# A change to a kernel

A Trainium2 kernel in raw Bass. Each change is traced through the code before it is run; then its result is given, and at the end why.

## The inputs

From the reference program:

~~~python
kernel_name = 'mk_seq_postln_d1_jaxref_r8_8e675a'
~~~

The reference program's inputs, by name, type and shape:

~~~text
L0_attn_x: float32 [4, 512, 256]
L0_attn_Wq: float32 [256, 256]
L0_attn_bq: float32 [256]
L0_attn_Wk: float32 [256, 256]
L0_attn_bk: float32 [256]
L0_attn_Wv: float32 [256, 256]
L0_attn_bv: float32 [256]
L0_attn_Wo: float32 [256, 256]
L0_attn_bo: float32 [256]
L0_ffn_w_gate: float32 [256, 8]
L0_ffn_w_gate_up: float32 [8, 256, 256]
L0_ffn_w_down: float32 [8, 128, 256]
L0_ffn_w_sh_gate_up: float32 [256, 1024]
L0_ffn_w_sh_down: float32 [512, 256]
~~~

## The kernel

This version passes the check below. Parts that the changes do not touch are left out, as marked.

~~~python
from contextlib import ExitStack
import numpy as np
import concourse.bass as bass
from concourse import mybir
F32 = mybir.dt.float32
F32R = mybir.dt.float32r
BF16 = mybir.dt.bfloat16
I32 = mybir.dt.int32
U32 = mybir.dt.uint32
ALU = mybir.AluOpType
ACT = mybir.ActivationFunctionType
AX = mybir.AxisListType
P = 128
NB, SEQ, D = 4, 512, 256
KD = D // P
NH, DH = 16, 16
HB = P // DH
NE, TOPK, IM, IS = 8, 2, 128, 512
CS = IS // P
TB = SEQ // P
T = NB * TB
TOK = NB * SEQ
NT = -(-((TOK * TOPK + NE * (P - 1)) // P) // 4) * 4
REG = TOK + P
SPARE = NE * REG
EPS_ATT, EPS_LN = 1e-6, 1e-5
AW = KD * 2 * D + KD * D + KD * D
WKV, WQ, WO = 0, KD * 2 * D, KD * 2 * D + KD * D
SH_GU = 0
SH_DN = SH_GU + KD * 2 * IS
EX = SH_DN + CS * D
EX_W = KD * 2 * IM + D
FW = EX + NE * EX_W
CHUNK = 512
NCH = FW // CHUNK
TAG = 2
HEAT = 12
DT = D + TAG + 1
UNIT = 2
EARLY_B = 3
LAST_ACT = 1
RING = 4
WORDS = NT // RING + 1
WORD_TILES = RING + 2
NTW = (WORDS + 1) * RING
E_BITS = (NE - 1).bit_length()
C_ID, C_BLK = 0, P
C_HEAD = C_BLK + P
C_DEC = C_HEAD + HB
C_EPS = C_DEC + TB
C_IOTA = C_EPS + TB
C_TRI = C_IOTA + NE
C_TILE = C_TRI + P
C_TOK = C_TILE + NTW
C_FILL = C_TOK + T
NC_ = C_FILL + TAG
RSQRT_MAGIC = 0x5F3759DF
def build(nc, xT, x, watt, batt, bq, wffn, wgate, consts, out):
    x_scat = nc.dram_tensor("x_slots", [SPARE + P, DT], F32).ap()
    y_scat = nc.dram_tensor("y_pairs", [2 * TOK, D], F32).ap()
    ctx = ExitStack()
    with ctx:
        def sb(name, shape, dt=F32):
            return ctx.enter_context(nc.sbuf_tensor(name, shape, dt))
        def sem(name):
            return ctx.enter_context(nc.semaphore(name))
# ... lines 67 to 74 left out
        wa_hi = sb("wa_hi", [P, AW], F32R)
# ... lines 76 to 79 left out
        xt_raw = sb("xt_raw", [P, 2, KD, SEQ])
        xt_hi = sb("xt_hi", [P, 2, KD, SEQ], F32R)
# ... lines 82 to 87 left out
        kvm = sb("kvm", [P, KD, P + HB])
# ... lines 89 to 123 left out
        fill = sb("fill", [P, DT])
        sg, hf = xt_raw[:, 0], xt_raw[:, 1]
        hh_hi = xt_hi[:, :, :, :].rearrange("p a k n -> p (a k) n")
        hh_lo = xt_lo[:, :, :, :].rearrange("p a k n -> p (a k) n")
        def hh_home(b):
            if b < NB - 2:
                return hh_hi, hh_lo
            if b == NB - 2:
                return (o[:, :].rearrange("p (c n) -> p c n", c=CS) for o in (wa_hi, wa_lo))
            return (o[:, 0:2, :, :].rearrange("p a k n -> p (a k) n") for o in (x1t_hi, x1t_lo))
        xg = o_sb
# ... lines 135 to 138 left out
        eh = q_t[:, 1, 0:2 * IM].rearrange("p (a n) -> p a n", a=2)
        def homes(o):
            return o.rearrange("p (n i j d) -> p n i j d", n=1, i=UNIT, j=TOPK, d=D)
        def flat(o, dims):
            return o.rearrange(f"p {dims} -> p ({dims})")
        free = [homes(flat(k_sb[:, :, :], "t d")), homes(flat(v_sb[:, :, :, :], "t k n")[:, 0:TB * D]),
                homes(flat(stage[:, :, :], "a n")), homes(flat(x1_t[:, :, :], "k n")),
                homes(flat(q_t[:, :, :], "k n")), homes(flat(o_sb[:, :, :], "t d")[:, 0:TB * D])]
        free += [homes(flat(xt_hi[:, n, :, :].bitcast(F32), "k n")) for n in range(2)]
        n_pair = len(free)
        pair = [free[n % n_pair][:, 0] for n in range(T // UNIT)]
        ident = cst[:, C_ID:C_ID + P]
        blk = cst[:, C_BLK:C_BLK + P]
        headm = cst[:, C_HEAD:C_HEAD + HB]
        bank = [ctx.enter_context(nc.psum_tensor(f"bank{i}", [P, 512], F32)) for i in range(8)]
        lg_bank = bank[7][:, 0:TB * NE]
        def shared_sum(b, t):
            return bank[((5, 6), (4, 7))[b % 2][t // 2]][:, (t % 2) * D:(t % 2 + 1) * D]
        def ranks_bank(b):
            return bank[5 if b == NB - 2 else 4]
        def x1t_bank(b, m):
            return bank[(4, 7)[m]] if b == NB - 1 else bank[2 + m]
        names = """
            heat_ready b_cleared ones_ready bf_ready bias_in bias_ready cst_in small_in
            watt_in0 watt_in0b watt_in1 watt_in2 kvw_split qw_split ow_split
# ... lines 164 to 175 left out
        S = {n: sem(n) for n in names}
# ... lines 177 to 179 left out
        xt_in = [S["xt_in0"], S["xt_in1"]]
# ... lines 181 to 201 left out
        def _(sp):
            def load_xt(b):
                sp.dma_start(xt_raw[:, b % 2], xT[b].rearrange("p (k n) -> p k n", k=KD)).then_inc(xt_in[b % 2], 16)
            def load_res(b):
                sp.dma_start(x1[:, b * TB:(b + 1) * TB, 0:D], x[b].rearrange("(t p) d -> p t d", p=P)
                             ).then_inc(S[f"res_in{b}"], 16)
            for k in range(KD):
                w = slice(WKV + k * 2 * D, WKV + (k + 1) * 2 * D)
                sp.dma_start(wa_raw[:, w], watt[:, w]).then_inc(S["watt_in0" if k == 0 else "watt_in0b"], 16)
            sp.dma_start(cst[:, :], consts).then_inc(S["cst_in"], 16)
            sp.dma_start(wa_raw[:, WQ:WO], watt[:, WQ:WO]).then_inc(S["watt_in1"], 16)
            sp.dma_start(bq_sb[:, :], bq).then_inc(S["small_in"], 16)
            sp.dma_start(wg_sb[:, :, :], wgate).then_inc(S["small_in"], 16)
            load_xt(1)
            sp.dma_start(wa_raw[:, WO:AW], watt[:, WO:AW]).then_inc(S["watt_in2"], 16)
            load_res(0)
            load_res(1)
            def load_chunk(i):
                if i >= 2:
                    sp.wait_ge(S["wf_split"], 2 * (i - 1))
                sp.dma_start(stage[:, i % 2, :], wffn[:, i * CHUNK:(i + 1) * CHUNK]).then_inc(stage_in[i % 2], 16)
            for i in range(NCH):
                if i == 3:
                    sp.wait_ge(S["fill_made"], 1)
                    sp.dma_start(x_scat[SPARE:SPARE + P, :], fill[:, :]).then_inc(S["spare_in"], 16)
                if i == 6:
                    sp.wait_ge(S["ow_split"], 2)
                    sp.wait_ge(S["kv_mm"], TB // 2)
                    load_res(2)
                    load_res(3)
                if i in (2, 6):
                    b = 2 if i == 2 else 3
                    sp.wait_ge(S["xhi_ready"], b - 1)
                    sp.wait_ge(S["xlo_ready"], b - 1)
                    sp.wait_ge(S["kv_mm"], TB // 2)
                    load_xt(b)
                load_chunk(i)
            sp.wait_ge(S["pads_out"], 1)
            for e in range(NE):
                pad = sp.value_load(pad_row[0:1, e:e + 1], min_val=0, max_val=SPARE - P)
                sp.dma_start(x_scat[bass.ds(pad, P), :], fill[:, :]).then_inc(S["pads_in"], 16)
            for b in range(NB):
                sp.wait_ge(S[f"scattered{b}"], 16 * TOPK * TB)
            sp.wait_ge(S["pads_in"], 16 * NE)
            sp.wait_ge(S["spare_in"], 16)
            sp.wait_ge(S["rows_out"], 1)
            def load_tile(j, u):
# ... lines 249 to 275 left out
        def _(pe):
# ... lines 277 to 281 left out
            def proj_kv(b, t):
                i = b * TB + t
                if t == 0 and b >= 1:
                    pe.wait_ge(S["xhi_ready"], b + 1)
                    pe.wait_ge(S["xlo_ready"], b + 1)
                if i >= 2:
                    pe.wait_ge(S["kv_out"], i - 1)
                o = bank[t % 2][:, :]
                for k in range(KD):
                    c = slice(t * P, (t + 1) * P)
                    w = slice(WKV + k * 2 * D, WKV + (k + 1) * 2 * D)
                    split3(o, xt_hi[:, b % 2, k, c], xt_lo[:, b % 2, k, c], wa_hi[:, w], wa_lo[:, w], k == 0, False)
                mm(o, one_f[:, :], b_row[:, 0:2 * D], start=False, stop=True).then_inc(S["kv_mm"], 1)
            def proj_q(b, ms=range(KD)):
                if b == 0:
                    pe.wait_ge(S["qw_split"], 2)
                for m in ms:
                    if b >= 1:
                        pe.wait_ge(S["q_out"], KD * (b - 1) + m + 1)
                    if b >= 3:
                        pe.wait_ge(S["x1f_out"], KD * (b - 3) + m + 1)
                    o = bank[2 + m][:, :]
                    for k in range(KD):
                        w = slice(WQ + k * D + m * P, WQ + k * D + (m + 1) * P)
                        last = split3(o, wa_hi[:, w], wa_lo[:, w], xt_hi[:, b % 2, k, :], xt_lo[:, b % 2, k, :],
                                      k == 0, k == KD - 1)
                    last.then_inc(S["q_mm"], 1)
            def k_t_v(b):
                pe.wait_ge(S["kv_out"], TB * (b + 1))
                if b >= 1:
                    pe.wait_ge(S["ot_hi_out"], KD * (b - 1) + 1)
                    pe.wait_ge(S["ot_lo_out"], KD * (b - 1) + 1)
                for m in range(KD):
# ... lines 315 to 319 left out
            def attend(b, ts):
                pe.wait_ge(S["kvm_out"], b + 1)
                pe.wait_ge(S["q_out"], KD * (b + 1))
                for t in ts:
                    if t >= 2:
                        pe.wait_ge(S["o_out"], TB * b + t - 1)
                    elif b >= 1:
                        pe.wait_ge(S["r_out"], TB * b)
                    o = bank[5 + t % 2]
                    for m in range(KD):
                        last = mm(o[:, m * (P + HB):(m + 1) * (P + HB)], q_t[:, m, t * P:(t + 1) * P], kvm[:, m, :],
                                  start=True, stop=True)
                    last.then_inc(S["num_mm"], 1)
            def o_transposed(b):
                if b >= 1:
                    pe.wait_ge(S["ot_lo_out"], KD * b)
                if b >= 2:
                    pe.wait_ge(S["lg_out"], 1 if b == 2 else 3)
                    pe.wait_ge(S["base_out"], b - 1)
                for t in range(TB):
                    pe.wait_ge(S["o_out"], TB * b + t + 1)
                    for m in range(KD):
                        last = nc.tensor.transpose(bank[(4, 7)[m]][:, t * P:(t + 1) * P],
                                                   o_sb[:, t, m * P:(m + 1) * P], ident)
                last.then_inc(S["ot_mm"], 1)
            def proj_o(b):
                pe.wait_ge(S["ot_hi_out"], KD * (b + 1))
                pe.wait_ge(S["ot_lo_out"], KD * (b + 1))
                if b == 0:
                    pe.wait_ge(S["ow_split"], 2)
                for t in range(TB):
                    if t >= 2:
                        pe.wait_ge(S["r_out"], TB * b + t - 1)
                    o = bank[5 + t % 2][:, 0:D]
                    mm(o, one_f[:, :], b_row[:, 2 * D:3 * D], start=True, stop=False)
                    for k in range(KD):
                        c = slice(t * P, (t + 1) * P)
                        w = slice(WO + k * D, WO + (k + 1) * D)
                        last = split3(o, ot_hi[:, k, c], ot_lo[:, k, c], wa_hi[:, w], wa_lo[:, w], False, k == KD - 1)
                    last.then_inc(S["y_mm"], 1)
            def x1_transposed(b):
                pe.wait_ge(S["x1_out"], TB * (b + 1))
                if b < NB - 2:
                    pe.wait_ge(S["q_out"], KD * (b + 3))
                for t in range(TB):
                    for m in range(KD):
                        last = nc.tensor.transpose(x1t_bank(b, m)[:, t * P:(t + 1) * P],
                                                   x1[:, b * TB + t, m * P:(m + 1) * P], ident)
                last.then_inc(S["x1t_mm"], 1)
            def router(b):
                pe.wait_ge(S["x1f_out"], KD * (b + 1))
                pe.wait_ge(S["ot_lo_out"], KD * (NB if b == NB - 1 else min(b + 2, NB - 1)))
                if b >= 1:
                    pe.wait_ge(S["lg_out"], b)
                for t in range(TB):
                    for k in range(KD):
                        last = mm(lg_bank[:, t * NE:(t + 1) * NE], x1_t[:, k, t * P:(t + 1) * P], wg_sb[:, k, :],
                                  start=(k == 0), stop=(k == KD - 1))
                last.then_inc(S["lg_mm"], 1)
            def ranks(b):
                pe.wait_ge(S["hot_out"], b + 1)
                if b == NB - 2:
                    pe.wait_ge(S["r_out"], T)
                elif b == NB - 1:
                    pe.wait_ge(S["x1f_out"], KD * NB)
                o = ranks_bank(b)[:, 0:(TB + 1) * NE]
                h = hot_m[:, b * TB * NE:(b + 1) * TB * NE]
                mm(o[:, 0:TB * NE], tri[:, :], h, start=True, stop=False, skip_group_check=True)
                for s in range(1, TB + 1):
                    last = mm(o[:, s * NE:], ones[:, :], h[:, 0:(TB + 1 - s) * NE], start=False, stop=(s == TB),
                              skip_group_check=True)
                last.then_inc(S["rank_mm"], 1)
            def shared_gu(b, c, part=None):
                i = b * CS + c
                if c == 0:
                    pe.wait_ge(S["x1hi_out"], KD * (b + 1))
                    pe.wait_ge(S["x1lo_out"], KD * (b + 1))
                if i >= 2:
                    pe.wait_ge(S["sh_out"], i - 1)
                elif i == 1:
                    pe.wait_ge(S["x1f_out"], KD * (NB - 1))
                for g in range(2) if part is None else (part,):
                    o = bank[2 * (i % 2) + g][:, :]
                    for k in range(KD):
                        w = slice(SH_GU + k * 2 * IS + g * IS + c * P, SH_GU + k * 2 * IS + g * IS + (c + 1) * P)
                        last = split3(o, wf_hi[:, w], wf_lo[:, w], x1t_hi[:, b, k, :], x1t_lo[:, b, k, :],
                                      k == 0, k == KD - 1)
                if part != 0:
                    last.then_inc(S["sgu_mm"], 1)
# ... lines 409 to 447 left out
            for b in range(NB):
                more = b + 1 < NB
                k_t_v(b)
                if more:
                    proj_kv(b + 1, 0)
                    proj_kv(b + 1, 1)
                    attend(b, range(0, 2))
                    if b >= 2:
                        ranks(b - 2)
                    proj_kv(b + 1, 2)
                    proj_kv(b + 1, 3)
                    attend(b, range(2, TB))
                    proj_q(b + 1, [0])
                    if b == 0:
                        o_transposed(b)
                        proj_q(b + 1, [1])
                    else:
                        proj_q(b + 1, [1])
                        o_transposed(b)
                        x1_transposed(b - 1)
                    proj_o(b)
                else:
                    pe.wait_ge(S["kv_out"], T)
                    pe.wait_ge(S["wf_split"], 2 * (EX // CHUNK))
                    shared_gu(0, 0)
                    attend(b, range(0, 2))
                    x1_transposed(b - 1)
                    attend(b, range(2, TB))
                    ranks(b - 2)
                    shared_gu(0, 1)
                    router(b - 1)
                    o_transposed(b)
                    shared_gu(0, 2)
                    proj_o(b)
                if 1 <= b < NB - 1:
                    router(b - 1)
            shared_gu(0, 3)
            ranks(NB - 2)
            shared_gu(1, 0)
            x1_transposed(NB - 1)
            shared_gu(1, 1, part=0)
            router(NB - 1)
            shared_gu(1, 1, part=1)
            pe.wait_ge(S["base_out"], NB - 1)
            shared_dn(0)
            ranks(NB - 1)
            shared_gu(1, 2)
            shared_gu(1, 3)
            shared_gu(2, 0)
            shared_gu(2, 1)
# ... lines 498 to 565 left out
        def _(act):
            copy, activation = nc.scalar.copy, nc.scalar.activation
            HS = SEQ // 2
            def load_half(h, into):
                act.dma_start(xt_raw[:, 0, :, h * HS:(h + 1) * HS],
                              xT[0].rearrange("p (k n) -> p k n", k=KD)[:, :, h * HS:(h + 1) * HS]).then_inc(into, 16)
            load_half(0, S["xt_half_in"])
            act.wait_ge(S["b_cleared"], 2)
            act.dma_start(b_raw[0:1, :], batt).then_inc(S["bias_in"], 16)
            act.dma_start(b_raw[32:33, :], batt).then_inc(S["bias_in"], 16)
            load_half(1, xt_in[0])
            copy(warm[:, 1:2], warm[:, 0:1])
            def split_x_hi(b):
                act.wait_ge(xt_in[b % 2], 16 * (b // 2 + 1))
                if b >= 2:
                    act.wait_ge(S["q_mm"], KD * (b - 1))
                for k in range(KD):
                    last = copy(xt_hi[:, b % 2, k, :], xt_raw[:, b % 2, k, :])
                last.then_inc(S["xhi_ready"], 1)
            def kv_out(b, t):
                act.wait_ge(S["kv_mm"], b * TB + t + 1)
                if b >= 1 and t == 0:
                    act.wait_ge(S["kvp_mm"], b)
                o = bank[t % 2]
                activation(k_sb[:, t, :], o[:, 0:D], ACT.Relu, scale=cst[:, C_DEC + t:C_DEC + t + 1])
                copy(v_sb[:, t, :, 0:P], o[:, D:2 * D].rearrange("p (k n) -> p k n", k=KD)).then_inc(S["kv_out"], 1)
            def q_out(b, ms=range(KD)):
                for m in ms:
                    act.wait_ge(S["q_mm"], KD * b + m + 1)
                    if b >= 1:
                        act.wait_ge(S["num_mm"], TB * b)
                    activation(q_t[:, m, :], bank[2 + m][:, :], ACT.Relu, bias=bq_sb[:, m:m + 1]).then_inc(S["q_out"], 1)
            def ot_hi_out(b):
                act.wait_ge(S["ot_mm"], b + 1)
                if b >= 1:
                    act.wait_ge(S["y_mm"], TB * b)
                for m in range(KD):
                    copy(ot_hi[:, m, :], bank[(4, 7)[m]][:, :]).then_inc(S["ot_hi_out"], 1)
            def x1_apply(b):
                if b == NB - 1:
                    act.wait_ge(S["nw_last_out"], 1)
                else:
                    act.wait_ge(S["nw_out"], b + 1)
                for t in range(TB):
                    r = x1[:, b * TB + t, 0:D]
                    activation(r, r, ACT.Identity, scale=nw[:, b, 1, t:t + 1], bias=nw[:, b, 3, t:t + 1]
                               ).then_inc(S["x1_out"], 1)
            def x1f_out(b):
                act.wait_ge(S["x1t_mm"], b + 1)
                if b >= 1:
                    act.wait_ge(S["lg_mm"], b)
                    act.wait_ge(S["x1lo_out"], KD * b)
                for m in range(KD):
                    copy(x1_t[:, m, :], x1t_bank(b, m)[:, :]).then_inc(S["x1f_out"], 1)
                act.wait_ge(S["x1f_out"], KD * (b + 1))
                for m in range(KD):
                    copy(x1t_hi[:, b, m, :], x1_t[:, m, :]).then_inc(S["x1hi_out"], 1)
            def weight_tags(b):
                ts = slice(b * TB, (b + 1) * TB)
                act.wait_ge(S["gap_out"], b + 1)
                activation(gaps[:, 1, ts], gaps[:, 0, ts], ACT.Tanh, scale=0.5).then_inc(S["tanh_out"], 1)
                act.wait_ge(S["tanh_out"], b + 1)
                activation(x1[:, ts, DT - 1], gaps[:, 1, ts], ACT.Identity, scale=0.5, bias=half[:, 0:1]
                           ).then_inc(S["wtag_out"], 1)
            def shared_sg(b, c):
                i = b * CS + c
                act.wait_ge(S["sgu_mm"], i + 1)
                if i >= 2:
                    act.wait_ge(S["sh_out"], i - 1)
                activation(sg[:, i % 2, :], bank[2 * (i % 2)][:, :], ACT.Silu).then_inc(S["sg_out"], 1)
            def shared_hh(b, c):
                i = b * CS + c
                act.wait_ge(S["sh_out"], i + 1)
                if c == 0 and b == 1:
                    act.wait_ge(S["sdn_mm"], 2)
                if c == 0 and b == NB - 2:
                    act.wait_ge(S["y_mm"], T)
                hi, _ = hh_home(b)
                copy(hi[:, c, :], hf[:, i % 2, :]).then_inc(S["shh_out"], 1)
            for h, (loaded, done) in enumerate(((S["xt_half_in"], S["xhi_half_out"]), (xt_in[0], S["xhi_ready"]))):
                n = slice(h * SEQ // 2, (h + 1) * SEQ // 2)
                act.wait_ge(loaded, 16)
                copy(xt_hi[:, 0, :, n], xt_raw[:, 0, :, n]).then_inc(done, 1)
            act.wait_ge(S["cst_in"], 16)
            for t in range(TB):
                kv_out(0, t)
            split_x_hi(1)
            act.wait_ge(S["small_in"], 32)
            q_out(0)
            for b in range(NB - 1):
                for t in range(TB):
                    kv_out(b + 1, t)
                if b >= 1:
                    x1_apply(b - 1)
                if b + 2 < NB:
                    split_x_hi(b + 2)
                if b == 0:
                    q_out(b + 1, [0])
                    ot_hi_out(b)
                    q_out(b + 1, [1])
                else:
                    q_out(b + 1)
                    if b == 2:
                        act.wait_ge(S["half_ready"], 1)
                        weight_tags(0)
                    ot_hi_out(b)
                if b >= 1:
                    x1f_out(b - 1)
            x1_apply(NB - 2)
            act.wait_ge(S["q_mm"], KD * NB)
            act.wait_ge(S["xlo_ready"], NB)
            shared_sg(0, 0)
            x1f_out(NB - 2)
            weight_tags(1)
            shared_sg(0, 1)
            shared_hh(0, 0)
            ot_hi_out(NB - 1)
            shared_hh(0, 1)
            weight_tags(2)
            shared_sg(0, 2)
            shared_hh(0, 2)
            x1_apply(NB - 1)
            shared_sg(0, 3)
            x1f_out(NB - 1)
            shared_hh(0, 3)
            shared_sg(1, 0)
            weight_tags(3)
            shared_sg(1, 1)
            shared_hh(1, 0)
            shared_hh(1, 1)
            for c in (2, 3):
                shared_sg(1, c)
                shared_hh(1, c)
            for c in range(CS):
                shared_sg(2, c)
                shared_hh(2, c)
# ... lines 702 to 772 left out
        def _(dve):
# ... lines 774 to 818 left out
            def kvm_out(b):
                dve.wait_ge(S["kvp_mm"], b + 1)
                if b >= 1:
                    dve.wait_ge(S["num_mm"], TB * b)
                for m in range(KD):
                    o = bank[4][:, m * (P + 1):(m + 1) * (P + 1)]
                    v.tensor_tensor(kvm[:, m, 0:P], o[:, 0:P], blk, ALU.mult)
                    last = v.tensor_scalar(kvm[:, m, P:P + HB], headm, o[:, P:P + 1], None, ALU.mult)
                last.then_inc(S["kvm_out"], 1)
            def o_out(b, t):
                dve.wait_ge(S["num_mm"], TB * b + t + 1)
                o = bank[5 + t % 2][:, 0:KD * (P + HB)].rearrange("p (k n) -> p k n", k=KD)
                zt = z[:, t % 2]
                link(v.tensor_scalar(zt, o[:, :, P:P + HB], cst[:, C_EPS + t:C_EPS + t + 1], None, ALU.add))
                link(v.reciprocal(zt, zt))
                if t == 0 and b >= 1:
                    dve.wait_ge(S["ot_mm"], b)
                for m in range(KD):
                    last = v.tensor_tensor(
                        o_sb[:, t, m * P:(m + 1) * P].rearrange("p (h e) -> p h e", h=HB),
                        o[:, m, 0:P].rearrange("p (h e) -> p h e", h=HB),
                        zt[:, m, :].unsqueeze(2).broadcast_to([P, HB, DH]), ALU.mult)
                last.then_inc(S["o_out"], 1)
            def ot_lo_out(b):
                if b >= 1:
                    dve.wait_ge(S["y_mm"], TB * b)
                for m in range(KD):
                    dve.wait_ge(S["ot_hi_out"], KD * b + m + 1)
                    v.tensor_tensor(ot_lo[:, m, :], bank[(4, 7)[m]][:, :], ot_hi[:, m, :].bitcast(F32),
                                    ALU.subtract).then_inc(S["ot_lo_out"], 1)
            def moments(b):
                dve.wait_ge(S[f"res_in{b}"], 16)
                def stats(t):
                    dve.wait_ge(S["r_out"], TB * b + t + 1)
                    v.bn_stats(stat[:, t, :], x1[:, b * TB + t, 0:D]).then_inc(S["st_out"], 1)
                for t in range(TB):
                    dve.wait_ge(S["y_mm"], TB * b + t + 1)
                    r = x1[:, b * TB + t, 0:D]
                    v.tensor_tensor(r, bank[5 + t % 2][:, 0:D], r, ALU.add).then_inc(S["r_out"], 1)
                    if t >= 1:
                        stats(t - 1)
                stats(TB - 1)
                dve.wait_ge(S["st_out"], TB * (b + 1))
                for t in range(TB):
                    v.bn_aggr(mv[:, b, t, :], stat[:, t, :]).then_inc(S["mom_out"], 1)
            def x1_norm(b):
                dve.wait_ge(S["mom_out"], TB * (b + 1))
                rstd(v, link, slice(b, b + 1), fused=True).then_inc(S["nw_last_out" if b == NB - 1 else "nw_out"], 1)
            def top_two(b):
                dve.wait_ge(S["lg_mm"], b + 1)
                ts = slice(b * TB, (b + 1) * TB)
                v.tensor_copy(logit[:, ts, :], lg_bank.rearrange("p (t e) -> p t e", t=TB)
                              ).then_inc(S["lg_out"], 1)
                dve.wait_ge(S["lg_out"], b + 1)
                for t in range(b * TB, (b + 1) * TB):
                    link(v.max(top_v[:, t, :], logit[:, t, :]))
                    last = v.max_index(top_i[:, t, :], top_v[:, t, :], logit[:, t, :])
                link(last)
                v.tensor_tensor(gaps[:, 0, ts], top_v[:, ts, 0], top_v[:, ts, 1], ALU.subtract).then_inc(S["gap_out"], 1)
                link(v.tensor_copy(ix_f[:, ts, :], top_i[:, ts, 0:TOPK]))
                es = slice(b * TB * NE, (b + 1) * TB * NE)
                iota = cst[:, C_IOTA:C_IOTA + NE].unsqueeze(1).broadcast_to([P, TB, NE])
                for j in range(TOPK):
                    last = v.tensor_tensor(hot[:, j, es].rearrange("p (t e) -> p t e", t=TB), iota,
                                           ix_f[:, ts, j:j + 1].broadcast_to([P, TB, NE]), ALU.is_equal)
                link(last)
                v.tensor_tensor(hot_m[:, es], hot[:, 0, es], hot[:, 1, es], ALU.add).then_inc(S["hot_out"], 1)
                v.tensor_copy(x1[:, ts, D], cst[:, C_TOK + b * TB:C_TOK + (b + 1) * TB]).then_inc(S["tags_out"], 1)
                v.tensor_copy(x1[:, ts, D + 1], ix_f[:, ts, 0]).then_inc(S["tags_out"], 1)
            def shared_h(b, c):
                i = b * CS + c
                dve.wait_ge(S["sg_out"], i + 1)
                if i >= 2:
                    dve.wait_ge(S["shh_out"], i - 1)
                    dve.wait_ge(S["shl_out"], i - 1)
                v.tensor_tensor(hf[:, i % 2, :], bank[2 * (i % 2) + 1][:, :], sg[:, i % 2, :], ALU.mult
                                ).then_inc(S["sh_out"], 1)
            def shared_lo(b, c):
                i = b * CS + c
                dve.wait_ge(S["shh_out"], i + 1)
                hi, lo = hh_home(b)
                v.tensor_tensor(lo[:, c, :], hf[:, i % 2, :], hi[:, c, :].bitcast(F32), ALU.subtract
                                ).then_inc(S["shl_out"], 1)
            def shared_out(b):
                for t in range(TB):
                    if t % 2 == 0:
                        dve.wait_ge(S["sdn_mm"], 2 * b + t // 2 + 1)
                    r = x1[:, b * TB + t, 0:D]
                    if t == 0:
                        dve.wait_ge(S[f"scattered{b}"], 16 * TOPK * TB)
                    if b >= EARLY_B:
                        dve.wait_ge(S["acc_out"], b * TB + t + 1)
                    v.tensor_tensor(r, shared_sum(b, t), r, ALU.add
                                    ).then_inc(S["sres_out"], 1)
            def slots(b):
                dve.wait_ge(S["rank_mm"], b + 1)
                o = ranks_bank(b)
                ts, es = slice(b * TB, (b + 1) * TB), slice(b * TB * NE, (b + 1) * TB * NE)
                v.tensor_tensor(base[:, b + 1, :], o[:, TB * NE:(TB + 1) * NE], base[:, b, :], ALU.add)
                ins = v.tensor_tensor(pos[:, es].rearrange("p (t e) -> p t e", t=TB),
                                      o[:, 0:TB * NE].rearrange("p (t e) -> p t e", t=TB),
                                      base[:, b, :].unsqueeze(1).broadcast_to([P, TB, NE]), ALU.add)
                ins.then_inc(S["base_out"], 1)
                dve.wait_ge(S["base_out"], b + 1)
                if b == NB - 1:
                    v.tensor_copy(pad_row[:, :], base[:, NB, :]).then_inc(S["pads_out"], 1)
                link(v.tensor_tensor(hot[:, :, es], hot[:, :, es], pos[:, es].unsqueeze(1).broadcast_to([P, TOPK, TB * NE]),
                                     ALU.mult))
                with nc.allow_low_precision(reason="row numbers are whole and below 2**24"):
                    v.tensor_reduce(slot[:, :, ts], hot[:, :, es].rearrange("p j (t e) -> p j t e", e=NE), AX.X, ALU.add
                                    ).then_inc(S["slots_out"], 1)
# ... lines 930 to 959 left out
                ins.then_inc(S["te_out"], 1)
            for b in range(NB - 1):
                kvm_out(b)
                if b >= 2:
                    top_two(b - 2)
                for t in range(TB):
                    o_out(b, t)
                    if b >= 1 and t == 1:
                        x1_norm(b - 1)
                    if b >= 2 and t == 2:
                        slots(b - 2)
                ot_lo_out(b)
                moments(b)
            b = NB - 1
            x1_norm(b - 1)
            kvm_out(b)
            o_out(b, 0)
            o_out(b, 1)
            top_two(b - 2)
            o_out(b, 2)
            slots(b - 2)
            o_out(b, 3)
            dve.wait_ge(S["xhi_ready"], NB)
            dve.wait_ge(S["q_mm"], KD * NB)
            dve.wait_ge(S["xlo_ready"], NB)
            shared_h(0, 0)
            shared_h(0, 1)
            top_two(b - 1)
            shared_lo(0, 0)
            ot_lo_out(b)
            shared_lo(0, 1)
            shared_h(0, 2)
            moments(b)
            x1_norm(b)
            slots(b - 1)
            shared_lo(0, 2)
            shared_h(0, 3)
            shared_lo(0, 3)
            shared_h(1, 0)
            top_two(b)
            slots(b)
            shared_h(1, 1)
            tile_counts()
            shared_lo(1, 0)
            shared_lo(1, 1)
            shared_out(0)
            shared_h(1, 2)
            tile_table()
            shared_lo(1, 2)
            shared_h(1, 3)
            tile_rows()
            shared_lo(1, 3)
            shared_h(2, 0)
            tile_words()
            shared_lo(2, 0)
            shared_h(2, 1)
            shared_lo(2, 1)
            for c in (2, 3):
                shared_h(2, c)
                shared_lo(2, c)
            shared_h(3, 0)
# ... lines 1021 to 1106 left out
        def _(pool):
# ... lines 1108 to 1113 left out
            pool.sem_inc(S["fill_made"], 1)
# ... lines 1115 to 1119 left out
            def split_x_lo(b):
                pool.wait_ge(S["xhi_ready"], b + 1)
                for k in range(KD):
                    last = g.tensor_tensor(xt_lo[:, b % 2, k, :], xt_raw[:, b % 2, k, :],
                                           xt_hi[:, b % 2, k, :].bitcast(F32), ALU.subtract)
                last.then_inc(S["xlo_ready"], 1)
            def split_chunk(i):
                pool.wait_ge(stage_in[i % 2], 16 * (i // 2 + 1))
                c = slice(i * CHUNK, (i + 1) * CHUNK)
                g.tensor_copy(wf_hi[:, c], stage[:, i % 2, :]).then_inc(S["wf_split"], 1)
                pool.wait_ge(S["wf_split"], 2 * i + 1)
                g.tensor_tensor(wf_lo[:, c], stage[:, i % 2, :], wf_hi[:, c].bitcast(F32), ALU.subtract
                                ).then_inc(S["wf_split"], 1)
            def x1_lo(b):
                pool.wait_ge(S["x1hi_out"], KD * (b + 1))
                for m in range(KD):
                    g.tensor_tensor(x1t_lo[:, b, m, :], x1_t[:, m, :], x1t_hi[:, b, m, :].bitcast(F32),
                                    ALU.subtract).then_inc(S["x1lo_out"], 1)
            def scatter(b):
                pool.wait_ge(S["slots_out"], b + 1)
                pool.wait_ge(S["tags_out"], 2 * (b + 1))
                pool.wait_ge(S["wtag_out"], b + 1)
                pool.wait_ge(S["x1_out"], TB * (b + 1))
                for t in range(b * TB, (b + 1) * TB):
                    for j in range(TOPK):
                        pool.indirect_dma_start(out=x_scat,
                                                out_offset=bass.IndirectOffsetOnAxis(ap=slot[:, j, t:t + 1], axis=0),
                                                in_=x1[:, t, :], in_offset=None).then_inc(S[f"scattered{b}"], 16)
            per = -(-NCH // (NB - 1))
            split_x_lo(1)
            done = 0
            for b in range(NB - 1):
                for n in range(per):
                    if b == 2 and n == 4:
                        scatter(0)
                        x1_lo(b - 1)
                    split_chunk(done)
                    done += 1
                    if n == 1 and b + 2 < NB:
                        split_x_lo(b + 2)
                    if n == 3 and b == 1:
                        x1_lo(b - 1)
            scatter(1)
            x1_lo(NB - 2)
            scatter(2)
            scatter(3)
            x1_lo(NB - 1)
            def send(j, u):
                pool.wait_ge(S["ey_out"], j + 1)
                pool.wait_ge(S["dst_out"], 2 * (j + 1))
# ... lines 1170 to 1194 left out
def kernel(**inputs):
# ... lines 1196 to 1214 left out
    aps = [nc.dram_tensor(f"in_{n}", v.shape, mybir.dt.from_np(v.dtype), kind="ExternalInput").ap()
           for n, v in arrays.items()]
    out = nc.dram_tensor("out_0", [NB, SEQ, D], F32, kind="ExternalOutput").ap()
# ... lines 1218 to 1221 left out
~~~

## The check

Each version is built for the chip and then run in the instruction-level simulator with its race detector on. The run must end, and the outputs must be finite and agree with the reference within bounds. A version can fail by a data race, a semaphore race, a deadlock, NaN or inf, wrong values, a read of memory that it has not written, or a refusal by the build. The simulator fills memory that was never written with NaN and refuses most reads of bytes that still belong to an earlier tile. The race detector takes semaphore waits and drains, with what follows from them, as order. Queue order serves between TensorE's matmuls and transposes, except in the row-tile case below; on another engine it does not order a compute instruction's write after an earlier compute instruction's read, whatever the distance. It also counts as data races, when nothing orders them, two engines on one PSUM bank and 32-partition quadrant, reads included; two matmuls from different row tiles of one tiling mode into one bank and quadrant; and two Pool instructions in which different Q7 cores both read or both write the same 16 partitions, the cores being counted from each operand's start partition. A wait on an engine's compute instruction covers its earlier compute instructions. Most reads of SBUF or PSUM bytes last written under another tensor's name are refused, padding included.

## Change 1, to the kernel above

~~~diff
--- before.py
+++ after.py
@@ -155,9 +155,9 @@
         def shared_sum(b, t):
             return bank[((5, 6), (4, 7))[b % 2][t // 2]][:, (t % 2) * D:(t % 2 + 1) * D]
         def ranks_bank(b):
-            return bank[5 if b == NB - 2 else 4]
+            return bank[4][:, 0:(TB + 1) * NE] if b == NB - 1 else bank[7][:, 2 * TB * NE:2 * TB * NE + (TB + 1) * NE]
         def x1t_bank(b, m):
-            return bank[(4, 7)[m]] if b == NB - 1 else bank[2 + m]
+            return bank[5 + m if b >= NB - 2 else m]
         names = """
             heat_ready b_cleared ones_ready bf_ready bias_in bias_ready cst_in small_in
             watt_in0 watt_in0b watt_in1 watt_in2 kvw_split qw_split ow_split
@@ -214,27 +214,23 @@
             sp.dma_start(wg_sb[:, :, :], wgate).then_inc(S["small_in"], 16)
             load_xt(1)
             sp.dma_start(wa_raw[:, WO:AW], watt[:, WO:AW]).then_inc(S["watt_in2"], 16)
-            load_res(0)
-            load_res(1)
             def load_chunk(i):
                 if i >= 2:
                     sp.wait_ge(S["wf_split"], 2 * (i - 1))
                 sp.dma_start(stage[:, i % 2, :], wffn[:, i * CHUNK:(i + 1) * CHUNK]).then_inc(stage_in[i % 2], 16)
-            for i in range(NCH):
-                if i == 3:
-                    sp.wait_ge(S["fill_made"], 1)
-                    sp.dma_start(x_scat[SPARE:SPARE + P, :], fill[:, :]).then_inc(S["spare_in"], 16)
-                if i == 6:
-                    sp.wait_ge(S["ow_split"], 2)
-                    sp.wait_ge(S["kv_mm"], TB // 2)
-                    load_res(2)
-                    load_res(3)
-                if i in (2, 6):
-                    b = 2 if i == 2 else 3
-                    sp.wait_ge(S["xhi_ready"], b - 1)
-                    sp.wait_ge(S["xlo_ready"], b - 1)
-                    sp.wait_ge(S["kv_mm"], TB // 2)
-                    load_xt(b)
+            load_res(0)
+            load_chunk(0)
+            load_chunk(1)
+            load_res(1)
+            for i in range(2, 6):
+                load_chunk(i)
+            sp.wait_ge(S["ow_split"], 2)
+            sp.wait_ge(S["kv_mm"], TB // 2)
+            load_res(2)
+            load_res(3)
+            sp.wait_ge(S["fill_made"], 1)
+            sp.dma_start(x_scat[SPARE:SPARE + P, :], fill[:, :]).then_inc(S["spare_in"], 16)
+            for i in range(6, NCH):
                 load_chunk(i)
             sp.wait_ge(S["pads_out"], 1)
             for e in range(NE):
@@ -286,6 +282,8 @@
                     pe.wait_ge(S["xlo_ready"], b + 1)
                 if i >= 2:
                     pe.wait_ge(S["kv_out"], i - 1)
+                if b == 3 and t < 2:
+                    pe.wait_ge(S["x1f_out"], t + 1)
                 o = bank[t % 2][:, :]
                 for k in range(KD):
                     c = slice(t * P, (t + 1) * P)
@@ -298,8 +296,6 @@
                 for m in ms:
                     if b >= 1:
                         pe.wait_ge(S["q_out"], KD * (b - 1) + m + 1)
-                    if b >= 3:
-                        pe.wait_ge(S["x1f_out"], KD * (b - 3) + m + 1)
                     o = bank[2 + m][:, :]
                     for k in range(KD):
                         w = slice(WQ + k * D + m * P, WQ + k * D + (m + 1) * P)
@@ -334,7 +330,8 @@
                 if b >= 1:
                     pe.wait_ge(S["ot_lo_out"], KD * b)
                 if b >= 2:
-                    pe.wait_ge(S["lg_out"], 1 if b == 2 else 3)
+                    pe.wait_ge(S["lg_out"], b - 1)
+                if b == NB - 1:
                     pe.wait_ge(S["base_out"], b - 1)
                 for t in range(TB):
                     pe.wait_ge(S["o_out"], TB * b + t + 1)
@@ -347,6 +344,8 @@
                 pe.wait_ge(S["ot_lo_out"], KD * (b + 1))
                 if b == 0:
                     pe.wait_ge(S["ow_split"], 2)
+                if b == NB - 1:
+                    pe.wait_ge(S["x1f_out"], KD * b)
                 for t in range(TB):
                     if t >= 2:
                         pe.wait_ge(S["r_out"], TB * b + t - 1)
@@ -360,7 +359,11 @@
             def x1_transposed(b):
                 pe.wait_ge(S["x1_out"], TB * (b + 1))
                 if b < NB - 2:
-                    pe.wait_ge(S["q_out"], KD * (b + 3))
+                    pe.wait_ge(S["kv_out"], TB * (b + 3))
+                elif b == NB - 2:
+                    pe.wait_ge(S["o_out"], T)
+                else:
+                    pe.wait_ge(S["r_out"], T)
                 for t in range(TB):
                     for m in range(KD):
                         last = nc.tensor.transpose(x1t_bank(b, m)[:, t * P:(t + 1) * P],
@@ -368,7 +371,8 @@
                 last.then_inc(S["x1t_mm"], 1)
             def router(b):
                 pe.wait_ge(S["x1f_out"], KD * (b + 1))
-                pe.wait_ge(S["ot_lo_out"], KD * (NB if b == NB - 1 else min(b + 2, NB - 1)))
+                if b >= 2:
+                    pe.wait_ge(S["base_out"], b)
                 if b >= 1:
                     pe.wait_ge(S["lg_out"], b)
                 for t in range(TB):
@@ -378,11 +382,11 @@
                 last.then_inc(S["lg_mm"], 1)
             def ranks(b):
                 pe.wait_ge(S["hot_out"], b + 1)
-                if b == NB - 2:
-                    pe.wait_ge(S["r_out"], T)
-                elif b == NB - 1:
-                    pe.wait_ge(S["x1f_out"], KD * NB)
-                o = ranks_bank(b)[:, 0:(TB + 1) * NE]
+                if b >= 1:
+                    pe.wait_ge(S["base_out"], b)
+                if b < NB - 2:
+                    pe.wait_ge(S["lg_out"], NB - 2)
+                o = ranks_bank(b)
                 h = hot_m[:, b * TB * NE:(b + 1) * TB * NE]
                 mm(o[:, 0:TB * NE], tri[:, :], h, start=True, stop=False, skip_group_check=True)
                 for s in range(1, TB + 1):
@@ -396,8 +400,8 @@
                     pe.wait_ge(S["x1lo_out"], KD * (b + 1))
                 if i >= 2:
                     pe.wait_ge(S["sh_out"], i - 1)
-                elif i == 1:
-                    pe.wait_ge(S["x1f_out"], KD * (NB - 1))
+                elif i == 0:
+                    pe.wait_ge(S["x1f_out"], KD * 2)
                 for g in range(2) if part is None else (part,):
                     o = bank[2 * (i % 2) + g][:, :]
                     for k in range(KD):
@@ -452,46 +456,41 @@
                     proj_kv(b + 1, 0)
                     proj_kv(b + 1, 1)
                     attend(b, range(0, 2))
-                    if b >= 2:
-                        ranks(b - 2)
                     proj_kv(b + 1, 2)
                     proj_kv(b + 1, 3)
                     attend(b, range(2, TB))
                     proj_q(b + 1, [0])
-                    if b == 0:
-                        o_transposed(b)
-                        proj_q(b + 1, [1])
-                    else:
-                        proj_q(b + 1, [1])
-                        o_transposed(b)
+                    if b >= 1:
                         x1_transposed(b - 1)
+                    o_transposed(b)
+                    proj_q(b + 1, [1])
                     proj_o(b)
+                    if b >= 1:
+                        router(b - 1)
                 else:
                     pe.wait_ge(S["kv_out"], T)
                     pe.wait_ge(S["wf_split"], 2 * (EX // CHUNK))
                     shared_gu(0, 0)
                     attend(b, range(0, 2))
+                    shared_gu(0, 1)
+                    attend(b, range(2, TB))
+                    ranks(b - 3)
+                    shared_gu(0, 2)
                     x1_transposed(b - 1)
-                    attend(b, range(2, TB))
                     ranks(b - 2)
-                    shared_gu(0, 1)
+                    shared_gu(0, 3)
+                    o_transposed(b)
+                    shared_gu(1, 0)
+                    proj_o(b)
                     router(b - 1)
-                    o_transposed(b)
-                    shared_gu(0, 2)
-                    proj_o(b)
-                if 1 <= b < NB - 1:
-                    router(b - 1)
-            shared_gu(0, 3)
+            shared_gu(1, 1)
             ranks(NB - 2)
-            shared_gu(1, 0)
             x1_transposed(NB - 1)
-            shared_gu(1, 1, part=0)
+            shared_gu(1, 2, part=0)
             router(NB - 1)
-            shared_gu(1, 1, part=1)
-            pe.wait_ge(S["base_out"], NB - 1)
+            shared_gu(1, 2, part=1)
             shared_dn(0)
             ranks(NB - 1)
-            shared_gu(1, 2)
             shared_gu(1, 3)
             shared_gu(2, 0)
             shared_gu(2, 1)
@@ -569,6 +568,9 @@
             def load_half(h, into):
                 act.dma_start(xt_raw[:, 0, :, h * HS:(h + 1) * HS],
                               xT[0].rearrange("p (k n) -> p k n", k=KD)[:, :, h * HS:(h + 1) * HS]).then_inc(into, 16)
+            def reload_xt(b):
+                act.wait_ge(S["xlo_ready"], b - 1)
+                act.dma_start(xt_raw[:, b % 2], xT[b].rearrange("p (k n) -> p k n", k=KD)).then_inc(xt_in[b % 2], 16)
             load_half(0, S["xt_half_in"])
             act.wait_ge(S["b_cleared"], 2)
             act.dma_start(b_raw[0:1, :], batt).then_inc(S["bias_in"], 16)
@@ -649,53 +651,54 @@
             act.wait_ge(S["cst_in"], 16)
             for t in range(TB):
                 kv_out(0, t)
+            reload_xt(2)
             split_x_hi(1)
             act.wait_ge(S["small_in"], 32)
             q_out(0)
             for b in range(NB - 1):
-                for t in range(TB):
-                    kv_out(b + 1, t)
+                kv_out(b + 1, 0)
+                kv_out(b + 1, 1)
+                if b == 0:
+                    reload_xt(3)
                 if b >= 1:
                     x1_apply(b - 1)
+                kv_out(b + 1, 2)
+                kv_out(b + 1, 3)
                 if b + 2 < NB:
                     split_x_hi(b + 2)
-                if b == 0:
-                    q_out(b + 1, [0])
-                    ot_hi_out(b)
-                    q_out(b + 1, [1])
-                else:
-                    q_out(b + 1)
-                    if b == 2:
-                        act.wait_ge(S["half_ready"], 1)
-                        weight_tags(0)
-                    ot_hi_out(b)
+                q_out(b + 1, [0])
+                ot_hi_out(b)
+                q_out(b + 1, [1])
                 if b >= 1:
                     x1f_out(b - 1)
-            x1_apply(NB - 2)
+            act.wait_ge(S["half_ready"], 1)
             act.wait_ge(S["q_mm"], KD * NB)
             act.wait_ge(S["xlo_ready"], NB)
             shared_sg(0, 0)
-            x1f_out(NB - 2)
-            weight_tags(1)
+            x1_apply(NB - 2)
             shared_sg(0, 1)
             shared_hh(0, 0)
+            weight_tags(0)
+            shared_hh(0, 1)
+            shared_sg(0, 2)
+            x1f_out(NB - 2)
+            shared_hh(0, 2)
+            shared_sg(0, 3)
             ot_hi_out(NB - 1)
-            shared_hh(0, 1)
-            weight_tags(2)
-            shared_sg(0, 2)
-            shared_hh(0, 2)
-            x1_apply(NB - 1)
-            shared_sg(0, 3)
-            x1f_out(NB - 1)
+            weight_tags(1)
             shared_hh(0, 3)
             shared_sg(1, 0)
-            weight_tags(3)
+            weight_tags(2)
             shared_sg(1, 1)
             shared_hh(1, 0)
+            x1_apply(NB - 1)
+            x1f_out(NB - 1)
             shared_hh(1, 1)
-            for c in (2, 3):
-                shared_sg(1, c)
-                shared_hh(1, c)
+            shared_sg(1, 2)
+            shared_hh(1, 2)
+            weight_tags(3)
+            shared_sg(1, 3)
+            shared_hh(1, 3)
             for c in range(CS):
                 shared_sg(2, c)
                 shared_hh(2, c)
@@ -823,7 +826,7 @@
                 for m in range(KD):
                     o = bank[4][:, m * (P + 1):(m + 1) * (P + 1)]
                     v.tensor_tensor(kvm[:, m, 0:P], o[:, 0:P], blk, ALU.mult)
-                    last = v.tensor_scalar(kvm[:, m, P:P + HB], headm, o[:, P:P + 1], None, ALU.mult)
+                    last = v.tensor_tensor(kvm[:, m, P:P + HB], o[:, P:P + 1].broadcast_to([P, HB]), headm, ALU.mult)
                 last.then_inc(S["kvm_out"], 1)
             def o_out(b, t):
                 dve.wait_ge(S["num_mm"], TB * b + t + 1)
@@ -960,61 +963,60 @@
                 ins.then_inc(S["te_out"], 1)
             for b in range(NB - 1):
                 kvm_out(b)
+                if b >= 1:
+                    x1_norm(b - 1)
+                o_out(b, 0)
+                o_out(b, 1)
                 if b >= 2:
                     top_two(b - 2)
-                for t in range(TB):
-                    o_out(b, t)
-                    if b >= 1 and t == 1:
-                        x1_norm(b - 1)
-                    if b >= 2 and t == 2:
-                        slots(b - 2)
+                o_out(b, 2)
+                o_out(b, 3)
                 ot_lo_out(b)
                 moments(b)
             b = NB - 1
+            kvm_out(b)
             x1_norm(b - 1)
-            kvm_out(b)
             o_out(b, 0)
             o_out(b, 1)
-            top_two(b - 2)
-            o_out(b, 2)
-            slots(b - 2)
-            o_out(b, 3)
             dve.wait_ge(S["xhi_ready"], NB)
             dve.wait_ge(S["q_mm"], KD * NB)
             dve.wait_ge(S["xlo_ready"], NB)
             shared_h(0, 0)
+            top_two(b - 2)
+            o_out(b, 2)
+            o_out(b, 3)
             shared_h(0, 1)
-            top_two(b - 1)
             shared_lo(0, 0)
-            ot_lo_out(b)
+            slots(b - 3)
             shared_lo(0, 1)
             shared_h(0, 2)
+            slots(b - 2)
+            shared_lo(0, 2)
+            shared_h(0, 3)
+            ot_lo_out(b)
+            shared_lo(0, 3)
+            shared_h(1, 0)
             moments(b)
             x1_norm(b)
+            top_two(b - 1)
+            shared_h(1, 1)
+            shared_lo(1, 0)
             slots(b - 1)
-            shared_lo(0, 2)
-            shared_h(0, 3)
-            shared_lo(0, 3)
-            shared_h(1, 0)
+            shared_lo(1, 1)
             top_two(b)
+            shared_h(1, 2)
+            shared_lo(1, 2)
             slots(b)
-            shared_h(1, 1)
+            shared_out(0)
             tile_counts()
-            shared_lo(1, 0)
-            shared_lo(1, 1)
-            shared_out(0)
-            shared_h(1, 2)
+            shared_h(1, 3)
             tile_table()
-            shared_lo(1, 2)
-            shared_h(1, 3)
+            shared_lo(1, 3)
             tile_rows()
-            shared_lo(1, 3)
             shared_h(2, 0)
             tile_words()
             shared_lo(2, 0)
-            shared_h(2, 1)
-            shared_lo(2, 1)
-            for c in (2, 3):
+            for c in (1, 2, 3):
                 shared_h(2, c)
                 shared_lo(2, c)
             shared_h(3, 0)
@@ -1145,25 +1147,29 @@
                         pool.indirect_dma_start(out=x_scat,
                                                 out_offset=bass.IndirectOffsetOnAxis(ap=slot[:, j, t:t + 1], axis=0),
                                                 in_=x1[:, t, :], in_offset=None).then_inc(S[f"scattered{b}"], 16)
-            per = -(-NCH // (NB - 1))
+            split_chunk(0)
+            split_chunk(1)
             split_x_lo(1)
-            done = 0
-            for b in range(NB - 1):
-                for n in range(per):
-                    if b == 2 and n == 4:
-                        scatter(0)
-                        x1_lo(b - 1)
-                    split_chunk(done)
-                    done += 1
-                    if n == 1 and b + 2 < NB:
-                        split_x_lo(b + 2)
-                    if n == 3 and b == 1:
-                        x1_lo(b - 1)
+            for i in range(2, 5):
+                split_chunk(i)
+            split_x_lo(2)
+            for i in range(5, 8):
+                split_chunk(i)
+            split_x_lo(3)
+            x1_lo(0)
+            x1_lo(1)
+            x1_lo(2)
+            scatter(0)
+            for i in range(8, 10):
+                split_chunk(i)
             scatter(1)
-            x1_lo(NB - 2)
+            for i in range(10, 12):
+                split_chunk(i)
             scatter(2)
             scatter(3)
-            x1_lo(NB - 1)
+            x1_lo(3)
+            for i in range(12, NCH):
+                split_chunk(i)
             def send(j, u):
                 pool.wait_ge(S["ey_out"], j + 1)
                 pool.wait_ge(S["dst_out"], 2 * (j + 1))
~~~

### Trace

1. Hunks in order.
 - `ranks_bank`: b=3 gives bank 4 columns 0:40, all others bank 7 columns 64:104. `x1t_bank`: banks 5,6 for b>=2, banks 0,1 for b<2.
 - SP: chunk loads reordered; `load_xt(2)`, `load_xt(3)` and their waits go; residual and spare loads move.
 - PE helpers: `proj_kv` gains an `x1f_out` wait, `proj_q` loses one; waits change in `o_transposed`, `proj_o`, `x1_transposed`, `router`, `ranks`, `shared_gu`.
 - PE main order: ranks, router, transposes and `shared_gu` move; the `base_out` wait before `shared_dn(0)` goes.
 - ACT: `reload_xt` added; loop and tail reordered (x1_apply, x1f_out, weight_tags, shared_hh).
 - DVE: `kvm` head column uses `tensor_tensor`; main order rewritten.
 - Pool: chunk splits, `split_x_lo`, `x1_lo` and scatters reordered.

2. Does `reload_xt(2)` overwrite `xt_raw[:, 0]` while it is read? It follows `kv_out(0, 3)`, which waits `kv_mm` >= 4, and it waits `xlo_ready` >= 1. Block 0's later projections need the hi half, so `kv_mm` 4 should order the ACT reads; `first_kv` and `split_first_x_lo` are partly left out. `reload_xt(3)` waits `xlo_ready` >= 2, reached by `split_x_lo(1)`, which itself waits `xhi_ready` >= 2. Both readers of `xt_raw[:, 1]` are therefore done. `xt_in0` goes 16 then 32, and `split_x_hi(2)` waits 32. Closed.

3. SP and Pool chunks. With KD=2, IS=512, CS=4, D=256: EX=3072, FW=9216, NCH=18, `EX // CHUNK`=6. `load_chunk(4)` waits `wf_split` 6, which is Pool's chunk 2, after `split_x_lo(1)`. That split waits `split_x_hi(1)`, fed by `load_xt(1)`, issued earlier. Chunk 6 follows `ow_split` and `kv_mm` 2; neither depends on chunk 6 in the printed lines. PE's wait of `wf_split` 12 needs chunks 0 to 5, and Pool reaches chunk 5 after `split_x_lo(2)`. No cycle here.

4. Banks 0 and 1. `x1_transposed(0)` waits `kv_out` >= 12, so bank reads for i=0..11 are over. `proj_kv(3, 0)` and `(3, 1)` then wait `x1f_out` 1 and 2, matching the copies from bank 0 and bank 1. `x1_transposed(1)` waits `kv_out` >= 16, and `shared_gu(0, 0)` waits `x1f_out` >= 4. Banks 2 and 3 for `shared_gu(0, 1)` sit after `attend(3, 0..1)`, which waits `q_out` >= 8. All ordered.

5. Banks 5, 6 and 7. `x1_transposed(2)` waits `o_out` >= 16, so DVE has finished the attend banks; `proj_o(3)` waits `x1f_out` >= 6 before writing there. `x1_transposed(3)` waits `r_out` >= 16; `router(3)` waits `x1f_out` >= 8 ahead of `shared_dn(0)`, whose output banks are 5 and 6. In bank 7, `ranks(0)` and `ranks(1)` wait `lg_out` >= 2, `o_transposed(3)` waits `base_out` >= 2, `router(2)` the same, `ranks(2)` waits `hot_out` >= 3 and `router(3)` waits `base_out` >= 3. The lost `ot_lo_out` wait in `router` is carried by `proj_o(b + 1)` just before it. No bank conflict found. `shared_dn` is left out, so its bank 4/7 waits for later b are not checked.

6. `kvm` operands: `o[:, P:P + 1].broadcast_to([P, HB])` is the only PSUM input and `headm` is SBUF. The Trainium skill's PSUM page allows VectorE at most one PSUM tensor input. Legal.

7. Blocks 0 to 2, order across engines. In block 2, PE runs `proj_q(3,[0])`, `x1_transposed(1)`, `o_transposed(2)`, `proj_q(3,[1])`, `proj_o(2)`, `router(1)`. ACT runs kv_out, `x1_apply(1)`, kv_out, `q_out(3,[0])`, `ot_hi_out(2)`, `q_out(3,[1])`, `x1f_out(1)`. `x1_apply(1)` needs `nw_out` 2 from `x1_norm(1)`, right after `kvm_out(2)`. `top_two(0)` needs `lg_mm` 1 from the previous trip. It advances.

8. Tail, first half, by values.
 - `shared_gu(0,0)` gives `sgu_mm` 1; ACT `sg_out` 1; DVE `sh_out` 1, then `top_two(1)` gives `lg_out` 2, `hot_out` 2.
 - `shared_gu(0,1)`, attend 2..3, `ranks(0)`; DVE `shared_h(0,1)`, `slots(0)` gives `base_out` 1.
 - `shared_gu(0,2)`, `x1_transposed(2)` (x1_out 12 from `x1_apply(2)`), `ranks(1)`, `slots(1)` gives `base_out` 2.
 - `shared_gu(0,3)`, `o_transposed(3)`, `shared_gu(1,0)`; ACT `ot_hi_out(3)`, `shared_hh(0,3)`, `shared_sg(1,0)`; DVE `ot_lo_out(3)`, `shared_lo(0,3)`, `shared_h(1,0)` gives `sh_out` 5.
 - `proj_o(3)`, `router(2)` gives `lg_mm` 3; DVE `moments(3)`, `x1_norm(3)`, `top_two(2)` gives `gap_out` 3; ACT passes `weight_tags(2)`.
 - PE `shared_gu(1,1)` (`sh_out` 4 met), `ranks(2)`. ACT `shared_sg(1,1)`; DVE `shared_h(1,1)` gives `sh_out` 6.

9. Does ACT's next call advance? The order is now
 `shared_hh(1, 0)`, `x1_apply(NB - 1)`, `x1f_out(NB - 1)`, `shared_hh(1, 1)`.
 `shared_hh` holds `if c == 0 and b == 1: act.wait_ge(S["sdn_mm"], 2)`. `hh_home(1)` is the same `hh_hi` as `hh_home(0)`, so this wait protects block 0's operands until `shared_dn(0)` has read them. `shared_out(0)` reads the block-0 sums after `sdn_mm` 1 and 2, so those two counts are those of `shared_dn(0)`.

10. Where is PE? After `ranks(NB - 2)` stands `x1_transposed(NB - 1)`, whose first line is `pe.wait_ge(S["x1_out"], TB * (b + 1))`, that is 16. `x1_out` stands at 12. Counts 13 to 16 come only from `x1_apply(3)` on ACT. `shared_dn(0)` comes after `x1_transposed(3)`, `shared_gu(1, 2, part=0)`, `router(3)` and the second part.

11. Cycle: ACT in `shared_hh(1, 0)` waits for `sdn_mm` 2, which needs PE past `x1_transposed(3)`; PE there waits for `x1_out` 16, which needs ACT past `shared_hh(1, 0)`. Could `sdn_mm` rise elsewhere? The body of `shared_dn` is unseen, but it cannot run earlier: its call stands after `shared_gu(1, 2, part=1)` in PE's stream. Could another engine raise `x1_out`? It is incremented only in `x1_apply`. In the version before, `x1_apply(NB - 1)` and `x1f_out(NB - 1)` came ahead of `shared_hh(1, 0)`, so the edge did not close.

12. Rest: DVE stops at `shared_lo(1, 0)`, waiting `shh_out` 5. Pool meanwhile can reach scatter(2), but `scatter(3)` waits `slots_out` 4, so it stops too, and SP waits for `pads_out`. Nothing outside breaks the loop.

13. Weighing: the bank and buffer moves examined are ordered, and no earlier race was found among the printed lines. The ACT/PE cycle depends on no timing and is met on every schedule. Forecast: the kernel deadlocks in the tail, with ACT at `sdn_mm` >= 2 and PE at `x1_out` >= 16.

Verdict before the run: it deadlocks (chance of passing: 3 in 100).

### Result

The version deadlocked.

~~~text
DeadlockException: Deadlock detected!
simulate(): machine quiescent with 22 timeline(s) still parked — deadlock:
  core 0 I-1510: parked on SemWait { wait: SyncWait { sync_type: semaphore, id: 148, ant_name: Some("x1_out"), wait_mode: sem_ge_imm, wait_value: Some(16), wait_reg: None }, receive_overhead_ns: 12 }
  core 0 I-4116: parked on SemWait { wait: SyncWait { sync_type: semaphore, id: 177, ant_name: Some("sdn_mm"), wait_mode: sem_ge_imm, wait_value: Some(2), wait_reg: None }, receive_overhead_ns: 8 }
  core 0 I-4878: parked on SemWait { wait: SyncWait { sync_type: semaphore, id: 175, ant_name: Some("shh_out"), wait_mode: sem_ge_imm, wait_value: Some(5), wait_reg: None }, receive_overhead_ns: 7 }
[cut]
~~~

## Trying a fix

Step 11 found this cycle: PE holds `x1_out` 16, ACT `sdn_mm` 2; DVE holds `shh_out` 5 (step 12; message cut). A second edge hides here: `router(3)` needs `base_out` 3, whose `slots(2)` follows blocked `shared_lo(1, 0)`. Both producers must precede their blocked neighbours.

~~~diff
--- before.py
+++ after.py
@@ -691,7 +691,7 @@
             weight_tags(2)
             shared_sg(1, 1)
-            shared_hh(1, 0)
             x1_apply(NB - 1)
             x1f_out(NB - 1)
+            shared_hh(1, 0)
             shared_hh(1, 1)
             shared_sg(1, 2)
@@ -1001,6 +1001,6 @@
             top_two(b - 1)
             shared_h(1, 1)
+            slots(b - 1)
             shared_lo(1, 0)
-            slots(b - 1)
             shared_lo(1, 1)
             top_two(b)
~~~

ACT now supplies `x1_out` 16 and `x1f_out` 8 before it waits for `sdn_mm` 2, and DVE supplies `base_out` 3 before it waits for `shh_out` 5. PE can then pass `router(3)` and reach `shared_dn(0)`. `ranks(3)` follows once `top_two(3)` has run. The main risk is the left-out code: waits in `shared_dn`, later bank reuse, and the late chunk splits against the reused `stage`. Those could show a race or another deadlock, but a pass is more likely. Chance of passing: 74 in 100.

The patched version passed the check.

The run confirms that the two swaps together let the kernel end with correct values; the patched version was not run on a chip. They cure the deadlock and add no wait. They give up the early place of `shared_hh(1, 0)` and of `shared_lo(1, 0)`. No run tested the `slots(b - 1)` hunk alone; it rests on the code. PE's order is another place, but an earlier `shared_dn(0)` would share banks 5 and 6 with `x1_transposed(3)`.

## Why change 1 failed

The rule comes from the code: each engine runs its stream in order, so a wait cannot be met by a call placed behind it, directly or through another engine. Before the change, `x1_apply(NB - 1)`, `x1f_out(NB - 1)` and `slots(b - 1)` all stood ahead of the block 1 calls that need `shared_dn(0)`. That protected both PE waits. A chip would hang too; the Trainium skill's page on hangs names unsatisfiable semaphore waits as a cause.

The trace in hindsight. The forecast was right, by the true cause. Steps 9 to 11 decided it.

The trace missed the second edge. Step 5 lists `router(3)`'s wait for `base_out` >= 3 as a protection, but no step asks whether `slots(2)` can supply it behind `shared_lo(1, 0)`. Moving only the ACT calls would by the code have left PE parked there.

Step 12 is false in "`scatter(3)` waits `slots_out` 4, so it stops too". `slots(2)` stands behind the blocked `shared_lo(1, 0)`, so `slots_out` stays at 2 and Pool already stops in `scatter(2)`, which waits for 3. Its "SP waits for `pads_out`" is false too: Pool has split chunks 0 to 11 only, so `wf_split` stays at 24 and SP already stops in `load_chunk(14)`, which waits for 26. In step 5 there is no `proj_o(b + 1)` for `router(3)`; there `proj_o(3)`, earlier in PE's stream, carries the lost wait.

Steps 2, 3 and 5 leaned on left-out parts (`first_kv`, `split_first_x_lo`, the lines that raise `ow_split`, `shared_dn`). Step 11 did too, but closed the doubt by the call's place in PE's stream, and the parked waits agree with it. The patched version's pass shows no fault in those parts under this check.

To carry over. When a call on one engine is moved ahead of another, list the waits inside it, conditional ones included, such as the one for c=0 of a reused buffer, and check that the engine supplying each count does not, before it supplies that count, itself wait, directly or through a third engine, on the calls now placed behind it.
